# A change to a kernel

A Trainium2 kernel in raw Bass. Each change is traced through the code before it is run; then its result is given, and at the end why.

## The inputs

From the reference program:

~~~python
kernel_name = 'mk_cond_seq_d2_seqx_r2_1871d7'
~~~

The reference program's inputs, by name, type and shape:

~~~text
x: float32 [8, 512, 576]
cond_1152: float32 [8, 576]
L0_cond_W_qkv: float32 [576, 1728]
L0_cond_b_qkv: float32 [1728]
L0_cond_W_proj: float32 [576, 576]
L0_cond_b_proj: float32 [576]
L0_cond_W_fc1: float32 [576, 2304]
L0_cond_b_fc1: float32 [2304]
L0_cond_W_fc2: float32 [2304, 576]
L0_cond_b_fc2: float32 [576]
L0_cond_W_ada: float32 [576, 3456]
L0_cond_b_ada: float32 [3456]
L1_cond_P: float32 [576, 64]
L1_cond_W: float32 [2016, 576]
L1_cond_b: float32 [2016]
~~~

## The kernel

This version passes the check below. Parts that the changes do not touch are left out, as marked.

~~~python
import concourse.bass as bass
import numpy as np
from concourse import mybir
from contextlib import ExitStack
BATCH, TOKENS, C = 8, 512, 576
HEADS = 16
HD = C // HEADS
FF = 4 * C
RANK = 64
PAR = 128
KT = 4
REM = C - KT * PAR
HALF = C // 2
TT = TOKENS // PAR
# ... lines 15 to 20 left out
W_PARTS, A_PARTS = 2 * KT + 1, 2 * KT + 2
# ... lines 22 to 25 left out
FULL_PASSES = [(_w, _a, PAR) for _w, _a, _ in PASSES]
QK_COLS = 2 * C
QK_TILES = QK_COLS // PAR
RING = 4
# ... lines 30 to 39 left out
    return out
MOVES = {(s, p): 0 for s in range(RING) for p in range(2)}
MOVES_AFTER = []
for _t in range(QK_TILES):
    for _h, _k, _r, _n, _p in pieces(_t):
        MOVES[_h % RING, _t % 2] += 3
    MOVES_AFTER.append(dict(MOVES))
def last_tile(h):
# ... lines 48 to 75 stand in the diff
    if unit[0] in ("el", "rv"):
        return 0
    early = {"ln": True, "v": unit[1] == 0, "qk": unit[1] < EARLY_QK}[unit[0]]
    return 1 if early else 0
PBUF = [_n % 3 for _n in range(SLOTS - 4)] + [0, 1, 2, 1]
PBUF_BEFORE = [next(_n - _d for _d in range(1, SLOTS) if PBUF[(_n - _d) % SLOTS] == PBUF[_n]) for _n in range(SLOTS)]
def is_there(b, n):
    return not isinstance(b, int) or 0 <= b * SLOTS + n < BATCH * SLOTS
PARTS_AT = {n: [] for n in range(SLOTS)}
ENDS_AT = {n: [] for n in range(-2, SLOTS)}
POS, _uses = {}, 0
for _n, _u in FIRST_SLOT:
    _two = _u[0] in ("v", "qk", "p")
    _last = _n + (_two and _u not in IN_ONE_SLOT)
    for _part in range(2 if _two else 1):
        PARTS_AT[min(_n + _part, _last)].append((_u, _part))
    ENDS_AT[_last].append(_u)
# ... lines 93 to 96 left out
for _it in range(-1, BATCH + 1):
    for _n, _u in FIRST_SLOT:
# ... lines 99 to 101 left out
G_SHIFT = G_TABLE[1, FIRST_SLOT[0][1]] - G_ALL
assert G_ALL % 2 == 0 and G_SHIFT % 2 == 0
for _it in range(0, BATCH - 1):
    for _n, _u in FIRST_SLOT:
        if (_it, _u) in G_TABLE and (_it > 0 or shift(_u) > 0):
            assert G_TABLE[_it, _u] == _it * G_ALL + G_SHIFT + POS[_u]
def g_use(it, unit):
    return G_TABLE[it, unit] if isinstance(it, int) else it * G_ALL + (G_SHIFT + POS[unit])
def g_bank(it, unit):
    return (G_TABLE[it, unit] if isinstance(it, int) else POS[unit]) % 2
def build(nc, x, cond_t, w_ada, b_ada, w_qk, b_qk, w_v, b_v, w_proj, b_proj, w_fc1, b_fc1, w_fc2,
# ... lines 113 to 116 left out
    def sem(name):
        return every.enter_context(nc.semaphore(name))
# ... lines 119 to 123 left out
        engine.nop(nofuse=True)
    with every:
        PB = [every.enter_context(nc.psum_tensor(f"bank{i}", [PAR, 512], fp32)) for i in range(8)]
        ident = sb(every, "ident", [PAR, PAR])
        adaT = sb(every, "adaT", [PAR, 4, KT + 1, BATCH])
# ... lines 129 to 178 left out
        STAGES = [(src, dst, n, t) for src, dst, n in SPLITS for t in range(KT + 1)]
        PROJ = 2 * (KT + 1)
        xb = x.rearrange("b (t p) c -> b p t c", p=PAR)
        def load_x(engine, b, tt):
            engine.dma_start(xln[:, tt, :].unsqueeze(1), xb[bass.ds(b, 1), :, tt, :].rearrange("o p c -> p o c")).then_inc(x_in[tt], 16)
# ... lines 184 to 190 left out
        def invert(pool, b, part):
# ... lines 192 to 195 left out
            pool.tensor_scalar(rstd[:, 0, first:end], mv[:, first:end, 1], LN_EPS, None, ALU.add).then_inc(rstd_step, 1)
            pool.wait_ge(rstd_step, done + 1)
            pool.tensor_tensor(rstd[:, 1, first:end], rstd[:, 0, first:end], mhalf[:, first:end], ALU.pow).then_inc(rstd_step, 1)
        def normalise(dve, b, tt):
            dve.wait_ge(rstd_step, 4 * b + (4 if tt == TT - 1 else 2))
            dve.tensor_scalar(xln[:, tt, :], xln[:, tt, :], mv[:, tt, 0:1], rstd[:, 1, tt:tt + 1],
                              ALU.subtract, ALU.mult).then_inc(ln_norm, 1)
        with nc.Block() as block:
            @block.sync
            def _(sp):
# ... lines 206 to 222 left out
            def _(pool):
# ... lines 224 to 236 left out
                for i, (src, dst, n, t) in enumerate(STAGES):
# ... lines 238 to 243 left out
                    if i == 2:
                        for part in INVERT_AT.values():
                            invert(pool, 0, part)
            @block.scalar
            def _(act):
                act.wait_ge(cond_in, 16)
                act.activation(siluT[:, :, :], cond[:, :, :], ACT.Silu).then_inc(silu_done, 1)
                for i, (src, dst, n, t) in enumerate(STAGES):
                    rows = PAR if t < KT else REM
                    act.wait_ge(stage_in[i % 3], 16 * (i // 3 + 1))
                    act.activation(dst[0:rows, t if t < KT else 2 * KT, :], stage[i % 3][0:rows, 0:n], ACT.Copy).then_inc(hi_done, 1)
                act.wait_ge(hi_done, len(STAGES))
                act.activation(wlast[0:REM, :], f32(wp[0:REM, 2 * KT, :]), ACT.Copy).then_inc(wlast_done, 1)
            @block.vector
            def _(dve):
# ... lines 259 to 263 left out
                for t in range(KT + 1):
                    dve.tensor_scalar(bvb[:, t, :], bvb[:, t, :], bv[:, t:t + 1], None, ALU.mult).then_inc(bvb_done, 1)
# ... lines 266 to 273 left out
                def split_lo(i):
                    src, dst, n, t = STAGES[i]
                    dve.wait_ge(hi_done, i + 1)
                    if t < KT:
                        dve.tensor_tensor(dst[:, KT + t, :], stage[i % 3][:, 0:n], f32(dst[:, t, :]), ALU.subtract).then_inc(lo_done, 1)
                    else:
                        dve.tensor_tensor(dst[REM:PAR, 2 * KT, :], stage[i % 3][0:REM, 0:n], f32(dst[0:REM, 2 * KT, :]), ALU.subtract).then_inc(lo_done, 1)
                dve.wait_ge(bada_in, 16)
                for i, (c0, n) in enumerate(ADA_CHUNKS):
                    dve.wait_ge(ada_mm, i + 1)
                    dve.tensor_tensor(ada[:, c0:c0 + n], PB[i % 2][0:BATCH, 0:n], bada[:, c0:c0 + n], ALU.add).then_inc(ada_rows, 1)
# ... lines 285 to 290 left out
                for j in range(4):
                    for rows, f0, f1 in ((PAR, 0, KT), (REM, KT, KT + 1)):
                        dve.tensor_scalar(adaT[0:rows, j, f0:f1, :],
                                          PB[4][0:rows, 40 * j + 8 * f0:40 * j + 8 * f1].rearrange("p (f b) -> p f b", b=BATCH),
                                          float(j % 2), None, ALU.add).then_inc(adaT_done, 1)
# ... lines 296 to 298 left out
                for half in range(2):
                    dve.tensor_tensor(beff[:, half * HALF:(half + 1) * HALF], PB[2 + half][:, 0:HALF],
                                      bproj[:, half * HALF:(half + 1) * HALF], ALU.add).then_inc(beff_done, 1)
# ... lines 302 to 308 left out
            def _(pe):
# ... lines 310 to 342 left out
        hT = sb(acts, "hT", [PAR, A_PARTS, TOKENS], fp32r)
        vv = sb(acts, "vv", [PAR, TT, HEADS, 2 * HD + 1], fp32r)
# ... lines 345 to 363 left out
        pick = sb(acts, "pick", [PAR, HEADS])
        lower = sb(acts, "lower", [RANK, HEADS])
        scaled = carry[0:RANK, BLOCKS * BATCH:BLOCKS * BATCH + 2 * RANK]
        wrot = sb(acts, "wrot", [PAR, KT + 1, PAR])
        small = sb(acts, "small", [RANK, 7])
        minus1, inv, less1, twice, shifted, placed, factor = (small[:, i:i + 1] for i in range(7))
        G, M, S, O = PB[0:2], PB[2:4], PB[4:6], PB[6]
# ... lines 371 to 377 stand in the diff
        moved = {(s, p): sem(f"moved{s}{p}") for s in range(RING) for p in range(2)}
        m_full, m_read, mT, mrow_done = sem("m_full"), sem("m_read"), sem("mT"), sem("mrow_done")
        mrow_in = [sem("mrow_in0"), sem("mrow_in1")]
        s_full, exp_f, exp_hi, p_lo, pv = sem("s_full"), sem("exp_f"), sem("exp_hi"), sem("p_lo"), sem("pv")
        ot_done, oT, recip_done, o_read, o_norm = sem("ot_done"), sem("oT"), sem("recip_done"), sem("o_read"), sem("o_norm")
        early_moved = sem("early_moved")
        ax_full, ax_free = sem("ax_full"), sem("ax_free")
# ... lines 385 to 395 left out
        def run_phases(engine, slot, between=None):
# ... lines 397 to 401 left out
        def pivot_matrix(phase, h):
            return lu[h % 2] if phase else chol[h % 2]
        def has_next(b):
            return not isinstance(b, int) or 0 <= b < BATCH - 1
        def units(b, named):
            return [u for u in named if not isinstance(b, int) or (b, u) in G_TABLE]
        def v_use(b, half, tt):
            return g_use(b - shift(("v", half, tt)), ("v", half, tt))
        with nc.Block() as block:
            @block.sync
            def _(sp):
                for key in MOVES:
                    sp.sem_inc(moved[key], 16)
                sp.wait_ge(fixed, CONSTANTS)
                def load_wrot(b, i):
                    cols = bass.ds((RV * b + i) * PAR, PAR)
                    sp.dma_start(wrot[:, 0:KT, :], w_rot[0:KT * PAR, cols].rearrange("(k p) n -> p k n", p=PAR)).then_inc(wrot_in, 16)
# ... lines 419 to 425 stand in the diff
                            load_wrot(b + (i + 1) // RV, (i + 1) % RV)
                    for _, t in [u for u in units(b, ENDS_AT[n]) if u[0] == "qk"]:
                        bt = b + shift(("qk", t))
                        sp.wait_ge(g_free, g_use(b, ("qk", t)) + 3)
                        seen = set()
                        for h, is_k, r, rows, p0 in pieces(t):
                            if h not in seen:
                                if is_there(bt, TT * (h - RING)):
                                    sp.wait_ge(s_full, bt * SLOTS + TT * (h - RING + 1))
                                seen.add(h)
                            hi, lo = qkhi[t % 2][p0:p0 + rows, :], qklo[t % 2][p0:p0 + rows, :]
                            dst = (ks if is_k else qs)[h % RING]
                            for j, part in enumerate((hi, hi, lo) if is_k else (hi, lo, hi)):
                                sp.dma_start(f32(dst[j * HD + r:j * HD + r + rows, :]), f32(part)).then_inc(moved[h % RING, t % 2], 16)
                run(sp, slot)
            @block.gpsimd
            def _(pool):
# ... lines 443 to 449 left out
                def pick_rows(b, phase):
                    pool.wait_ge(row_ready, b * HEADS + 1 + phase)
                    alone(pool)
                    first = (b - phase * (BATCH // 2)) * HEADS
                    pool.tensor_copy(pick[:, :], ident[:, bass.ds(first, HEADS)]).then_inc(picked, 1)
                    pool.tensor_copy(lower[:, :], below[:, bass.ds(first, HEADS)]).then_inc(picked, 1)
                def cholesky_step(b, h):
                    base = (b * HEADS + h) * CHOLESKY_OPS + 1
                    old, new = chol[h % 2][0:RANK, :], chol[(h + 1) % 2][0:RANK, :]
                    pool.wait_ge(g_free, g_use(b, ("el", h)) + 3)
# ... lines 460 to 463 left out
                    pool.tensor_tensor(placed[:, :], prow[:, 0:1], pick[0:RANK, h:h + 1], ALU.mult).then_inc(elim, 1)
                    pool.wait_ge(elim, base + 2)
                    alone(pool)
                    pool.tensor_scalar(factor[:, :], old[:, 0:1], inv[:, :], lower[:, h:h + 1], ALU.mult, ALU.mult).then_inc(elim, 1)
                    pool.tensor_tensor(dcol[:, :], dcol[:, :], placed[:, :], ALU.add).then_inc(elim, 1)
                    pool.wait_ge(elim, base + 4)
                    alone(pool)
                    pool.tensor_scalar(scaled[:, 1:2 * RANK], prow[:, 1:2 * RANK], factor[:, :], None, ALU.mult).then_inc(elim, 1)
                    pool.tensor_copy(new[:, 2 * RANK - 1:2 * RANK], factor[:, :]).then_inc(elim, 1)
                    pool.wait_ge(elim, base + 6)
                    pool.tensor_tensor(new[:, 0:2 * RANK - 1], old[:, 1:2 * RANK], scaled[:, 1:2 * RANK], ALU.add).then_inc(elim, 1)
                    pool.wait_ge(elim, base + 7)
                    pool.sem_inc(row_ready, 1)
                def turn_to_signs():
# ... lines 478 to 480 left out
                    pool.tensor_tensor(chol[0][0:RANK, RANK:2 * RANK], chol[0][0:RANK, RANK:2 * RANK], ident[0:RANK, 0:RANK],
                                       ALU.add).then_inc(elim, 1)
                    pool.wait_ge(elim, base + 2)
                    alone(pool)
                    pool.tensor_scalar(lu[0][0:RANK, :], chol[0][0:RANK, 0:RANK], invroot[:, :], None, ALU.mult).then_inc(elim, 1)
# ... lines 486 to 488 left out
                def sign_step(b, h):
                    base = ((b - BATCH // 2) * HEADS + h) * SIGN_OPS + SIGNS
                    old, new = lu[h % 2][0:RANK, :], lu[(h + 1) % 2][0:RANK, :]
                    pool.wait_ge(g_free, g_use(b, ("el", h)) + 3)
# ... lines 493 to 495 left out
                    pool.tensor_scalar(twice[:, :], prow[:, 0:1], 0.0, 2.0, ALU.is_ge, ALU.mult).then_inc(elim, 1)
                    pool.tensor_scalar(less1[:, :], prow[:, 0:1], -1.0, None, ALU.add).then_inc(elim, 1)
                    pool.wait_ge(elim, base + 2)
                    pool.tensor_tensor(shifted[:, :], less1[:, :], twice[:, :], ALU.add).then_inc(elim, 1)
                    pool.tensor_tensor(placed[:, :], twice[:, :], pick[0:RANK, h:h + 1], ALU.mult).then_inc(elim, 1)
# ... lines 501 to 505 left out
                    pool.tensor_scalar(factor[:, :], old[:, 0:1], inv[:, :], lower[:, h:h + 1], ALU.mult, ALU.mult).then_inc(elim, 1)
                    pool.wait_ge(elim, base + 7)
                    alone(pool)
                    pool.tensor_scalar(scaled[:, 1:RANK], prow[:, 1:RANK], factor[:, :], None, ALU.mult).then_inc(elim, 1)
                    pool.wait_ge(elim, base + 8)
                    pool.tensor_tensor(new[:, 0:RANK - 1], old[:, 1:RANK], scaled[:, 1:RANK], ALU.add).then_inc(elim, 1)
# ... lines 512 to 517 left out
                def load_residual(b):
                    if not isinstance(b, int) or b < BATCH - 1:
                        pool.wait_ge(g_full, g_use(b, ("ln", KT)) + 1)
# ... lines 521 to 523 left out
                    pool.dma_start(xln[:, :, :].unsqueeze(1), xb[bass.ds(b, 1)].rearrange("o p t c -> p o t c")).then_inc(r_in, 16)
                    if not isinstance(b, int) or b >= 1:
                        pool.wait_ge(g_free, g_use(b, ("p", TT - 1, 1)) + 3)
                    pool.dma_start(gate[:, :], ada_d[bass.ds(b, 1), 2 * C:3 * C].partition_broadcast(PAR)).then_inc(gate_in, 16)
                def divide(b, n):
                    h = (n // TT - 1) % HEADS
                    pool.wait_ge(o_read, b * HEADS + n // TT + 1)
# ... lines 531 to 534 left out
                    else:
                        if h == EARLY and (not isinstance(b, int) or b >= 1):
                            pool.wait_ge(g_full, g_use(b, ("tr", TT - 1)) + 1)
                        head = oo[:, :, h * HD:(h + 1) * HD]
                    pool.tensor_tensor(head, oraw[h % 2][:, :, :], recip[h % 2][:, :].unsqueeze(2).to_broadcast([PAR, TT, HD]), ALU.mult).then_inc(o_norm, 1)
                def add_x(b, it, qt):
                    pool.wait_ge(r_in, 16 * (b + 1))
                    pool.wait_ge(g_free, g_use(it, ("p", qt, 1)) + 3)
                    pool.tensor_tensor(xln[:, qt, :], xln[:, qt, :], xo[qt % 2][:, :], ALU.add).then_inc(xo_done, 1)
                    pool.wait_ge(xo_done, b * TT + qt + 3)
                    pool.dma_start(x1b[bass.ds(b, 1), :, qt, :].rearrange("o p c -> p o c"), xln[:, qt, :].unsqueeze(1)).then_inc(x1_out[qt], 16)
                def slot(b, n, phase):
                    if n % TT == 3 and is_there(b, n - TT):
                        divide(b, n)
                    for _, qt, half in [u for u in units(b, ENDS_AT.get(n - 2, [])) if u[0] == "p"]:
                        if half == 1:
                            add_x(b - 1, b, qt)
                    if n == 0 and is_there(b, 0):
                        pick_rows(b, phase)
                    if n in STEP_SLOT and is_there(b, 0):
                        (sign_step if phase else cholesky_step)(b, STEP_SLOT[n])
                    if n in INVERT_AT and has_next(b):
                        invert(pool, b + 1, INVERT_AT[n])
                    if n in LOAD_AT and has_next(b):
                        load_next_x(b + 1, LOAD_AT[n])
                    if n == RESIDUAL_SLOT and is_there(b, 0):
                        load_residual(b)
                run_phases(pool, slot, turn_to_signs)
                for tt in range(TT):
                    pool.wait_ge(x1_out[tt], 16 * BATCH)
            @block.scalar
            def _(act):
# ... lines 567 to 579 stand in the diff
                    act.activation(vv[:, tt, 8 * half:8 * half + 8, 0:HD], G[g_bank(it, u)][:, 0:HALF].rearrange("p (h d) -> p h d", d=HD), ACT.Copy).then_inc(v_hi, 1)
                def qk_his(it, t):
                    u = ("qk", t)
                    b = it + shift(u)
                    act.wait_ge(g_full, g_use(it, u) + 1)
                    for (ring, parity), total in MOVES.items():
                        if parity == t % 2 and total:
                            before = MOVES_AFTER[t - 2][ring, parity] if t >= 2 else 0
                            act.wait_ge(moved[ring, parity], b * (16 * total) + 16 * (before + 1))
                    act.activation(qkhi[t % 2][:, :], G[g_bank(it, u)][:, :], ACT.Identity, bias=bqk[:, t:t + 1]).then_inc(qk_hi, 1)
                def a_his(it, qt):
                    u = ("tr", qt)
                    g = g_bank(it, u)
                    act.wait_ge(ax_full, (it - 1) * TT + qt + 1)
                    act.activation(aT[:, 0:KT, :], XA, ACT.Copy).then_inc(a_hi, 1)
                    act.wait_ge(g_full, g_use(it, u) + 1)
                    act.activation(aT[0:REM, 2 * KT, :], G[g][0:REM, 0:PAR], ACT.Copy).then_inc(a_hi, 1)
                    act.activation(aT[REM:PAR, 2 * KT, :], G[g][0:REM, 0:PAR], ACT.Copy).then_inc(a_hi, 1)
                def probabilities(b, n):
# ... lines 599 to 601 left out
                    act.activation(phi[PBUF[n]][:, :], S[n % 2][:, :], ACT.Exp, scale=SCALE).then_inc(exp_hi, 1)
                    if is_there(b, n - 2):
                        act.wait_ge(p_lo, b * SLOTS + n - 1)
                    act.activation(pf[n % 2][:, :], S[n % 2][:, :], ACT.Exp, scale=SCALE).then_inc(exp_f, 1)
                def take_o(b, n):
                    ho = b * HEADS + n // TT - 1
                    act.wait_ge(pv, b * SLOTS + n)
                    act.wait_ge(oT, ho + 1)
                    act.activation(ots[(n // TT - 1) % 2][:, :], O[0:2 * HD + 1, :], ACT.Copy).then_inc(ot_done, 1)
                def copy_mrow(b, h):
                    act.wait_ge(mT, b * HEADS + h + 1)
                    if is_there(b, TT * (h - 2)):
                        act.wait_ge(mrow_in[h % 2], b * (8 * HEADS) + 16 * (h // 2))
                    act.activation(mrow[h % 2][:, :], XM, ACT.Copy).then_inc(mrow_done, 1)
                def move_mrow(b, h):
                    act.wait_ge(mrow_done, b * HEADS + h + 2)
                    act.dma_start(f32(qs[h % RING][MROW:MROW + 1, :]), f32(mrow[h % 2][:, :])).then_inc(mrow_in[h % 2], 16)
                def move_early(b):
                    act.wait_ge(o_norm, b * HEADS + EARLY + 2)
                    if not isinstance(b, int) or b >= 1:
                        act.wait_ge(g_full, g_use(b, ("tr", TT - 1)) + 1)
                    act.activation(oo[:, :, 0:EARLY * HD], early[:, :, :], ACT.Copy).then_inc(early_moved, 1)
                def slot(b, n):
# ... lines 625 to 632 left out
                    if n == EARLY_SLOT and is_there(b, 0):
                        move_early(b)
                    for u in units(b, ENDS_AT.get(n - ACT_LAG, [])):
                        if u[0] == "ln":
# ... lines 637 to 639 left out
                        if u[0] == "qk":
                            qk_his(b, u[1])
                        if u[0] == "tr":
# ... lines 643 to 645 left out
            def _(dve):
                for i in range(RING):
                    dve.memset(f32(ks[i][:, :]), 1.0).then_inc(fixed, 1)
                dve.memset(f32(vv[:, :, :, :]), 1.0).then_inc(fixed, 1)
                dve.memset(f32(hT[REM:PAR, A_PARTS - 1, :]), 0.0).then_inc(fixed, 1)
                dve.memset(f32(aT[REM:PAR, A_PARTS - 1, :]), 1.0).then_inc(fixed, 1)
                dve.memset(wrot[REM:PAR, KT, :], 0.0).then_inc(fixed, 1)
# ... lines 653 to 667 stand in the diff
                def v_los(it, half, tt):
                    u = ("v", half, tt)
                    dve.wait_ge(v_hi, (it + shift(u)) * (2 * TT) + TT * half + tt + 1)
                    heads = vv[:, tt, 8 * half:8 * half + 8, :]
                    dve.tensor_tensor(heads[:, :, HD + 1:2 * HD + 1], G[g_bank(it, u)][:, 0:HALF].rearrange("p (h d) -> p h d", d=HD),
                                      f32(heads[:, :, 0:HD]), ALU.subtract).then_inc(g_free, 1)
                def qk_los(it, t):
                    u = ("qk", t)
                    dve.wait_ge(qk_hi, (it + shift(u)) * QK_TILES + t + 1)
                    dve.scalar_tensor_tensor(qklo[t % 2][:, :], G[g_bank(it, u)][:, :], bqk[:, t:t + 1], f32(qkhi[t % 2][:, :]),
                                             ALU.add, ALU.subtract).then_inc(g_free, 1)
                def a_los(it, qt):
                    g = g_bank(it, ("tr", qt))
# ... lines 681 to 683 left out
                    dve.tensor_tensor(aT[0:REM, A_PARTS - 1, :], G[g][0:REM, 0:PAR], f32(aT[0:REM, 2 * KT, :]),
                                      ALU.subtract).then_inc(g_free, 1)
                def gated(it, qt, half):
# ... lines 687 to 691 left out
                    dve.wait_ge(g_full, g_use(it, u) + 1)
                    dve.tensor_tensor(xo[qt % 2][:, cols], G[g_bank(it, u)][:, 0:HALF], gate[:, cols], ALU.mult).then_inc(g_free, 1)
                def take_row(it, h, phase):
                    u, width = ("el", h), pivot_matrix(phase, h).shape[1]
                    dve.wait_ge(g_full, g_use(it, u) + 1)
                    dve.tensor_copy(prow[:, 0:width], G[g_bank(it, u)][0:RANK, 0:width]).then_inc(g_free, 1)
                def take_rotation(it, i):
                    u = ("rv", i)
                    dve.wait_ge(g_full, g_use(it, u) + 1)
                    dve.tensor_copy(vT[:, bass.ds(RV * it + i, 1), :],
                                    G[g_bank(it, u)][:, 0:BATCH].unsqueeze(1)).then_inc(g_free, 1)
                def row_max(b, m):
                    dve.wait_ge(m_full, b * SLOTS + m + 1)
                    if m % TT == 0 and is_there(b, m - 2 * TT):
                        dve.wait_ge(mT, b * HEADS + m // TT - 1)
# ... lines 707 to 713 left out
                def read_o(b, n):
                    ho, i = b * HEADS + n // TT - 1, (n // TT - 1) % 2
# ... lines 716 to 719 left out
                    pair = view[:, :, 0:2 * (HD + 1)].rearrange("p t (two d) -> p t d two", two=2)[:, :, 0:HD, :]
                    dve.wait_ge(recip_done, ho + 1)
                    dve.tensor_reduce(oraw[i][:, :, :], pair, AX.X, ALU.add).then_inc(o_read, 1)
                def slot(b, n, phase):
                    if is_there(b, n + MAX_LEAD - 1):
                        row_max(b, n + MAX_LEAD - 1)
                    if is_there(b, n):
# ... lines 727 to 735 stand in the diff
                        if u[0] == "v":
                            v_los(b, u[1], u[2])
                        if u[0] == "qk":
                            qk_los(b, u[1])
                        if u[0] == "tr":
# ... lines 741 to 746 stand in the diff
                            take_rotation(b, u[1])
                    if n in STAT_AT and has_next(b):
                        statistics(dve, b + 1, STAT_AT[n])
                    if n in LN_NORM_AT and has_next(b):
                        normalise(dve, b + 1, LN_NORM_AT[n])
                run_phases(dve, slot)
            @block.tensor
            def _(pe):
                pe.sem_inc(oT, 2)
                pe.wait_ge(fixed, CONSTANTS)
                def halves(part, passes):
# ... lines 758 to 760 left out
                def transpose_x(it, f):
                    rows = PAR if f < KT else REM
                    u = ("ln", f)
                    pe.wait_ge(g_free, g_use(it, u) + 1)
                    alone(pe)
                    for tt in range(TT):
                        if f == 0:
                            pe.wait_ge(ln_norm, (it + 1) * TT + tt + 1)
                        mm = pe.transpose(G[g_bank(it, u)][0:rows, tt * PAR:(tt + 1) * PAR], xln[:, tt, f * PAR:f * PAR + rows], ident[:, :])
                    mm.then_inc(g_full, 1)
# ... lines 771 to 776 stand in the diff
                                       wv[0:rows, w, half * HALF:(half + 1) * HALF], start=first, stop=last)
                    if part == 1:
                        mm.then_inc(g_full, 1)
# ... lines 780 to 786 stand in the diff
                        mm = pe.matmul(G[g_bank(it, u)][:, :], wqk[0:rows, w, t * PAR:(t + 1) * PAR], hT[0:rows, a, :],
                                       start=first, stop=last)
                    if part == 1:
                        mm.then_inc(g_full, 1)
                def transpose_out(it, qt):
                    u = ("tr", qt)
                    g = g_bank(it, u)
                    if qt == 0:
                        pe.wait_ge(o_norm, it * HEADS + 2)
                        pe.wait_ge(early_moved, it)
                    pe.wait_ge(o_read, it * HEADS + (TR_SLOT[qt] // TT + 1 if is_there(it, 0) else 1))
                    if is_there(it, TR_SLOT[qt] + 5):
                        pe.wait_ge(mrow_done, it * HEADS + (TR_SLOT[qt] + 5) // TT + 2)
# ... lines 800 to 802 left out
                    pe.wait_ge(g_free, g_use(it, u) + 1)
                    alone(pe)
                    pe.transpose(G[g][0:REM, 0:PAR], oo[:, qt, KT * PAR:C], ident[:, :]).then_inc(g_full, 1)
                def project(it, qt, half, part):
                    u = ("p", qt, half)
                    cols = slice(half * HALF, (half + 1) * HALF)
                    bank = G[g_bank(it, u)][:, 0:HALF]
                    if part == 0:
                        pe.wait_ge(g_free, g_use(it, u) + 1)
                        if half == 0:
                            pe.wait_ge(ax_free, (it - 1) * TT + qt + 1)
                            pe.wait_ge(g_free, g_use(it, ("tr", qt)) + 3)
                    for (w, a, rows), first, last in halves(part, FULL_PASSES):
                        weights = wlast[:, cols] if last else wp[0:rows, w, cols]
                        mm = pe.matmul(bank, aT[0:rows, a, :], weights, start=first, stop=last)
                    if part == 1:
                        mm.then_inc(g_full, 1)
                def broadcast_row(it, h, phase):
                    u, matrix = ("el", h), pivot_matrix(phase, h)
                    pe.wait_ge(g_free, g_use(it, u) + 1)
                    pe.wait_ge(picked, 2 * it + 2)
                    pe.wait_ge(row_ready, it * HEADS + h + 1 + phase)
                    alone(pe)
                    pe.matmul(G[g_bank(it, u)][:, 0:matrix.shape[1]], pick[:, h:h + 1].to_broadcast([PAR, PAR]), matrix[:, :],
                              start=True, stop=True).then_inc(g_full, 1)
                def rotation_rows(it, i):
                    u = ("rv", i)
                    pe.wait_ge(g_free, g_use(it, u) + 1)
                    pe.wait_ge(wrot_in, (RV * it + i) * 32 + 32)
                    alone(pe)
                    for t in range(KT + 1):
                        mm = pe.matmul(G[g_bank(it, u)][:, 0:BATCH], wrot[:, t, :], siluT[:, t, :], start=(t == 0), stop=(t == KT))
                    mm.then_inc(g_full, 1)
                def scores_for_max(b, m):
                    h, bm = m // TT % HEADS, b + m // SLOTS
# ... lines 838 to 846 left out
                def transpose_max(b, h):
                    pe.wait_ge(m_read, b * SLOTS + TT * (h + 1) + 2)
                    pe.wait_ge(mrow_done, b * HEADS + h + 1)
                    if is_there(b, TT * (h - 3)):
                        pe.wait_ge(o_read, b * HEADS + h - 1)
                    pe.transpose(XM, negm[h % 2][:, :], ident[:, :]).then_inc(mT, 1)
                def scores(b, m):
                    h, kt = m // TT % HEADS, m % TT
                    if kt == 0:
                        pe.wait_ge(mrow_in[h % 2], b * (8 * HEADS) + 16 * (m // TT // 2 + 1))
# ... lines 857 to 860 left out
                def values(b, n):
                    h, kt = n // TT, n % TT
                    if kt == 0:
                        pe.wait_ge(ot_done, b * HEADS + h + 1)
                    if h % 8 == 0:
                        pe.wait_ge(g_free, v_use(b, h // 8, kt) + 3)
# ... lines 867 to 870 left out
                def transpose_o(b, n):
                    ho, i = b * HEADS + n // TT - 1, (n // TT - 1) % 2
                    pe.wait_ge(ot_done, ho + 2)
                    pe.wait_ge(o_read, ho + 1)
                    if is_there(b, n + 3):
                        pe.wait_ge(mrow_done, b * HEADS + (n + 3) // TT + 2)
                    for _, qt in [u for u in units(b, ENDS_AT[n - 2] if n > 1 else []) if u[0] == "tr"]:
# ... lines 878 to 882 left out
                def slot(b, n, phase):
# ... lines 884 to 891 left out
                    for u, part in PARTS_AT[n]:
                        if not units(b, [u]):
                            continue
                        if u[0] == "ln":
# ... lines 896 to 898 left out
                        if u[0] == "qk":
                            qk_tile(b, u[1], part)
                        if u[0] == "tr":
# ... lines 902 to 904 left out
                        if u[0] == "el":
                            broadcast_row(b, u[1], phase)
                        if u[0] == "rv":
# ... lines 908 to 937 left out
        def chunk_normalise(dve, n, tt):
            dve.wait_ge(rstd2_step, 2 * (n * CT + tt) + 2)
            dve.tensor_scalar(xa[:, :], xa[:, :], mv2[:, 0:1], rstd2[:, 1:2], ALU.subtract, ALU.mult).then_inc(ln2, 1)
        def chunk_invert(pool, n, tt):
# ... lines 942 to 944 left out
            pool.tensor_scalar(rstd2[:, 0:1], mv2[:, 1:2], LN_EPS, None, ALU.add).then_inc(rstd2_step, 1)
# ... lines 946 to 973 left out
        WS = []
# ... lines 975 to 986 left out
        with nc.Block() as block:
            @block.sync
            def _(sp):
# ... lines 990 to 1000 left out
            def _(pool):
                def load(n):
                    src, _, _, rows = WS[n]
# ... lines 1004 to 1018 left out
            def _(act):
                for n, (src, hi, lo, rows) in enumerate(WS):
                    act.wait_ge(wst_in[n % NS], 16 * (n // NS + 1))
                    act.activation(hi, wst[n % NS][0:rows, :], ACT.Copy).then_inc(whi, 1)
            @block.vector
            def _(dve):
# ... lines 1025 to 1029 left out
                step(dve.tensor_scalar(upper[0:RANK, :], below[:, :], 2.0, 1.0, ALU.mult, ALU.add))
# ... lines 1031 to 1037 left out
                for b in range(2):
                    half = slice(b * RANK, (b + 1) * RANK)
                    dve.memset(same[half, half], 1.0).then_inc(skew_set, 1)
                    for j in range(2):
                        rows = slice(j * RANK, (j + 1) * RANK)
                        dve.tensor_tensor(skew[half, :, half].rearrange("p q (k two) -> p two k q", two=2)[:, j, :, :],
                                          vT[rows, :, :].rearrange("p k (q two) -> p two k q", two=2)[:, b, :, :],
                                          upper[rows, :].rearrange("p (k two) -> p two k", two=2)[:, j, :].unsqueeze(2).to_broadcast([RANK, BLOCKS, PAIRS]),
                                          ALU.mult).then_inc(skew_set, 1)
                dve.wait_ge(skew_set, 8)
                step(dve.tensor_tensor(y1[:, :, :], skew[:, :, :], skew[:, :, :], ALU.mult))
                dve.tensor_reduce(sq_sum[:, :], y1[:, :, :], AX.X, ALU.add).then_inc(rmm_in, 1)
                chunk_statistics(dve, 0, 0)
                step(dve.tensor_tensor(su[0:RANK, :], scol[:, :], invroot[:, :], ALU.mult))
                step(dve.tensor_copy(su[RANK:PAR, :], su[0:RANK, :]))
                dve.wait_ge(ut_mm, 1)
                for half in range(2):
                    dve.tensor_scalar(UT[:, half * HALF:(half + 1) * HALF], PB[6 + half][:, 0:HALF], su[:, 0:1], None, ALU.mult).then_inc(ut_done, 1)
# ... lines 1056 to 1061 left out
                step(dve.tensor_scalar(half_of[:, :, :], over[:, :, :], -0.5, 1.0, ALU.mult, ALU.add))
                n = SQUARINGS
                while n > 1:
                    n //= 2
                    step(dve.tensor_tensor(half_of[:, 0:n, :], half_of[:, 0:n, :], half_of[:, n:2 * n, :], ALU.mult))
                step(dve.tensor_tensor(skew[:, :, :], skew[:, :, :], half_of[:, 0, :].unsqueeze(2).to_broadcast(SQ), ALU.mult))
                dve.tensor_scalar(nskew[:, :, :], skew[:, :, :], -1.0, None, ALU.mult).then_inc(rmm_in, 1)
# ... lines 1069 to 1074 left out
                def series(out, c0, c1, c2, c3):
                    step(dve.tensor_scalar(flat(out), flat(y1), c1, None, ALU.mult))
                    step(dve.scalar_tensor_tensor(out=flat(out), in0=flat(y2), scalar=c2, in1=flat(out), op0=ALU.mult, op1=ALU.add))
                    if c3:
                        step(dve.scalar_tensor_tensor(out=flat(out), in0=flat(y3), scalar=c3, in1=flat(out), op0=ALU.mult, op1=ALU.add))
                    step(dve.tensor_scalar(flat(RT), flat(eye8), c0, None, ALU.mult))
                    step(dve.tensor_tensor(flat(out), flat(out), flat(RT), ALU.add))
# ... lines 1082 to 1087 left out
                step(dve.tensor_tensor(flat(ev), flat(ev), PB[6][:, :], ALU.add))
                step(dve.tensor_copy(flat(R), flat(od)))
                series(od, c[1], c[3], c[5], 0.0)
                dve.tensor_tensor(flat(od), flat(od), PB[7][:, :], ALU.add).then_inc(rmm_in, 1)
                dve.wait_ge(rmm, 7)
                dve.tensor_tensor(flat(R), flat(ev), PB[5][:, :], ALU.add).then_inc(sq_done, 1)
                dve.tensor_tensor(flat(RT), flat(ev), PB[5][:, :], ALU.subtract).then_inc(sq_done, 1)
                dve.sem_inc(sq_done, 2)
                with dve.Fori(0, SQUARINGS) as k:
                    dve.wait_ge(sq_done, 4 * k + 4)
                    dve.tensor_copy(take[:, :], over[:, bass.ds(k, 1), :].rearrange("p o b -> p (o b)")).then_inc(take_set, 1)
                    dve.wait_ge(take_set, k + 1)
                    for g, batches in enumerate(GROUPS):
# ... lines 1101 to 1104 left out
                        for m, bank in ((R, PB[2 * g]), (RT, PB[2 * g + 1])):
# ... lines 1106 to 1121 left out
            def _(pe):
# ... lines 1123 to 1176 left out
        Y, F, G = PB[0:4], PB[4:6], PB[6:8]
        EXTRAS = {1: ("t", 0), 2: ("z", 0), 3: ("o", 0), 4: ("t", 1), 5: ("z", 1), 6: ("o", 1), 9: ("ln", 0), 13: ("ln", 1)}
        STATS_AT, NORM_AT = {6: 0, 11: 1}, {7: 0, 12: 1}
        K_POS = {("t", 0): 0, ("z", 0): 2, ("o", 0): 3, ("t", 1): 5, ("z", 1): 7, ("o", 1): 8, ("ln", 0): 10, ("ln", 1): 12}
# ... lines 1181 to 1207 left out
        with nc.Block() as block:
            @block.sync
            def _(sp):
                sp.wait_ge(padded, PADS)
                def load_xa(n, tt):
                    if tt == 1:
                        sp.wait_ge(k_full, k_use(n - 1, ("ln", 0)) + 2)
                    elif not isinstance(n, int) or n >= 1:
                        sp.wait_ge(k_full, k_use(n - 2, ("ln", 1)) + 2)
                    return xa[:, :].unsqueeze(1)
                def chunk(b, j):
                    n = b * NC + j
                    bn, first = (b, (j + 1) * CT) if j + 1 < NC else (b + 1, 0)
                    if chunk_exists(n + 1) and chunk_exists(n):
                        sp.dma_start(load_xa(n + 1, 0), x1c[bass.ds(bn, 1), :, first, :].rearrange("o p c -> p o c")).then_inc(xa_in, 16)
                    if j == 0 and chunk_exists(n):
# ... lines 1224 to 1228 left out
                        sp.dma_start(gate2[:, :], ada_d[bass.ds(b, 1), 5 * C:6 * C].partition_broadcast(PAR)).then_inc(gate2_in, 16)
# ... lines 1230 to 1233 left out
                        sp.dma_start(ecur[:, 0:KT, :].unsqueeze(1), e_d[bass.ds(b, 1), :, 0:KT * RANK].rearrange("o p (f e) -> p o f e", e=RANK)).then_inc(e_in, 16)
                        sp.dma_start(ecur[0:REM, KT, :].unsqueeze(1), e_d[bass.ds(b, 1), 0:REM, KT * RANK:(KT + 1) * RANK].rearrange("o p e -> p o e")).then_inc(e_in, 16)
                    if chunk_exists(n - 1):
                        bp, jp = (b, j - 1) if j else (b - 1, NC - 1)
                        sp.wait_ge(out_done, 2 * CT * n)
                        sp.dma_start(outc[bass.ds(bp, 1), :, jp * CT:(jp + 1) * CT, :].rearrange("o p t c -> p o t c"), xs[:, :, :].unsqueeze(1)).then_inc(xs_out, 16)
                        sp.wait_ge(xs_out, 16 * n)
                        alone(sp)
                    if chunk_exists(n):
                        sp.dma_start(xs[:, :, :].unsqueeze(1), x1c[bass.ds(b, 1), :, j * CT:(j + 1) * CT, :].rearrange("o p t c -> p o t c")).then_inc(xs_in, 16)
                    if chunk_exists(n + 1):
                        sp.dma_start(load_xa(n + 1, 1), x1c[bass.ds(bn, 1), :, first + 1, :].rearrange("o p c -> p o c")).then_inc(xa_in, 16)
                run_chunks(sp, chunk)
            @block.gpsimd
            def _(pool):
                def chunk(b, j):
                    n = b * NC + j
                    if chunk_exists(n - 1):
                        for k in range(2 * CT):
# ... lines 1253 to 1256 left out
                            pool.tensor_tensor(xs[:, tt, cols], xs[:, tt, cols], yg[k % 2], ALU.add).then_inc(x2_done, 1)
                    if j == 0 and chunk_exists(n):
                        pool.wait_ge(gate2_in, 32 * (b + 1))
                        pool.tensor_tensor(gb2[:, :], gate2[:, :], gb2[:, :], ALU.mult).then_inc(gb2_done, 1)
# ... lines 1261 to 1263 left out
                    if chunk_exists(n):
                        pool.wait_ge(xs_in, 16 * (n + 1))
                        for tt in range(CT):
                            pool.tensor_tensor(xs[:, tt, :], xs[:, tt, :], gb2[:, :], ALU.add).then_inc(xs_biased, 1)
# ... lines 1268 to 1271 left out
            def _(act):
                def chunk(b, j):
                    n = b * NC + j
                    for ft in range(FT):
                        m = n * FT + ft
                        if chunk_exists(n):
# ... lines 1278 to 1280 left out
                            act.activation(ghi[ft % 2][:, :], F[ft % 2][:, 0:CH], ACT.Gelu_apprx_tanh, bias=b1[:, ft:ft + 1]).then_inc(gelu_hi, 1)
                            act.activation(F[ft % 2][:, 0:CH], F[ft % 2][:, 0:CH], ACT.Gelu_apprx_tanh, bias=b1[:, ft:ft + 1]).then_inc(gelu_f, 1)
                        unit = EXTRAS.get(ft - 1)
                        if unit and unit[0] == "z" and extra_exists(n, unit):
                            act.wait_ge(k_full, k_use(n, unit) + 1)
                            for row in (0, RANK):
                                act.activation(dz_high[row:row + RANK, :], G[K_POS[unit] % 2][0:RANK, 0:PAR], ACT.Copy).then_inc(dz_hi, 1)
                        if unit and unit[0] == "ln" and extra_exists(n, unit):
# ... lines 1289 to 1292 left out
                            act.activation(h[:, 0:KT, span], main[:, :].rearrange("p (f t) -> p f t", t=PAR), ACT.Copy).then_inc(h_hi, 1)
                            act.wait_ge(mod_done, i * (KT + 1) + KT + 1)
                            act.activation(h[0:REM, 2 * KT, span], rest[0:REM, 0:PAR], ACT.Copy).then_inc(h_hi, 1)
                            act.activation(h[REM:PAR, 2 * KT, span], rest[0:REM, 0:PAR], ACT.Copy).then_inc(h_hi, 1)
                run_chunks(act, chunk)
            @block.vector
            def _(dve):
# ... lines 1300 to 1312 left out
                def gated(bp, n):
                    dve.wait_ge(fc2_mm, (n + 1) * FT)
                    dve.wait_ge(gate2_in, 32 * (bp + 1))
                    for k in range(2 * CT):
# ... lines 1317 to 1319 left out
                        dve.tensor_tensor(yg[k % 2], Y[k][:, 0:HALF], gate2[:, k % 2 * HALF:(k % 2 + 1) * HALF], ALU.mult).then_inc(y_read, 1)
                def modulate(it, bn, tt):
                    unit = ("ln", tt)
                    for f in range(KT + 1):
                        rows, bank = (PAR, G[K_POS[unit] % 2]) if f < KT else (REM, G[(K_POS[unit] + 1) % 2])
                        at = bank[0:rows, f % KT * PAR:(f % KT + 1) * PAR]
                        if f in (0, KT):
                            dve.wait_ge(k_full, k_use(it, unit) + f // KT + 1)
                        dve.tensor_scalar(at, at, adaT[0:rows, 3, f, bass.ds(bn, 1)], adaT[0:rows, 2, f, bass.ds(bn, 1)],
                                          ALU.mult, ALU.add).then_inc(mod_done, 1)
# ... lines 1330 to 1338 left out
                def take(it, unit):
# ... lines 1340 to 1342 left out
                    if kind == "t":
                        if tt == 0:
                            dve.wait_ge(x2_done, 2 * CT * it)
                        dve.tensor_copy(x2T[:, 0:KT, :], G[pos % 2][:, :].rearrange("p (f t) -> p f t", t=PAR)).then_inc(k_free, 1)
                        dve.wait_ge(k_full, use + 2)
                        dve.tensor_copy(x2T[0:REM, KT, :], G[(pos + 1) % 2][0:REM, 0:PAR]).then_inc(k_free, 1)
# ... lines 1349 to 1352 left out
                    else:
                        for half in range(2):
# ... lines 1355 to 1357 left out
                            dve.tensor_tensor(xs[:, tt, cols], xs[:, tt, cols], G[(pos + half) % 2][:, 0:HALF], ALU.add).then_inc(k_free, 1)
# ... lines 1359 to 1384 left out
            def _(pe):
# ... lines 1386 to 1404 left out
                def extra(b, j, unit):
# ... lines 1406 to 1436 left out
                    else:
                        for half in range(2):
                            pe.wait_ge(k_free, use + 2)
                            alone(pe)
                            bank, cols = (here, there)[half][:, 0:HALF], slice(half * HALF, (half + 1) * HALF)
                            pe.matmul(bank, dz_high[:, :], U2[:, cols], start=True, stop=False)
                            pe.matmul(bank, dz_low[:, :], U2[:, cols], start=False, stop=True).then_inc(k_full, 1)
                def chunk(b, j):
                    n = b * NC + j
                    for ft in range(FT):
                        if chunk_exists(n) and ft + 1 < FT:
                            fc1(n * FT + ft + 1, ft + 1, h2T[j % 2])
                        if ft + 1 == FT and chunk_exists(n + 1):
                            pe.wait_ge(k_free, k_use(n, ("ln", 1)) + 4)
# ... lines 1451 to 1456 left out
def lay_out(inputs):
    def get(name):
        return np.asarray(inputs[name])
# ... lines 1460 to 1505 left out
~~~

## The check

Each version is built for the chip and then run in the instruction-level simulator with its race detector on. The run must end, and the outputs must be finite and agree with the reference within bounds. A version can fail by a data race, a semaphore race, a deadlock, NaN or inf, wrong values, a read of memory that it has not written, or a refusal by the build. The simulator fills memory that was never written with NaN and refuses most reads of bytes that still belong to an earlier tile.

## Change 1, to the kernel above

~~~diff
--- before.py
+++ after.py
@@ -48,28 +48,30 @@
     return -(-2 * HD * (h + 1) // PAR) - 1
 SLOTS = TT * HEADS
 EARLY_QK = 3
-FIRST_SLOT = [(0, ("v", 1, 0)), (2, ("v", 1, 1)), (4, ("qk", 3)), (6, ("v", 1, 2)), (7, ("tr", 0)), (9, ("p", 0, 0)),
-              (11, ("p", 0, 1)), (11, ("tr", 1)), (12, ("qk", 4)), (14, ("p", 1, 0)), (15, ("qk", 5)), (17, ("p", 1, 1)),
-              (19, ("tr", 2)), (20, ("v", 1, 3)), (21, ("p", 2, 0)), (22, ("p", 2, 1)), (23, ("tr", 3)), (24, ("qk", 6)),
-              (26, ("p", 3, 0)), (28, ("p", 3, 1)), (31, ("qk", 7)), (36, ("qk", 8)), (41, ("ln", 0)), (42, ("ln", 1)),
-              (43, ("ln", 2)), (44, ("ln", 3)), (45, ("ln", 4)), (48, ("qk", 0)), (50, ("v", 0, 0)), (52, ("qk", 1)),
-              (54, ("v", 0, 1)), (57, ("v", 0, 2)), (59, ("qk", 2)), (61, ("v", 0, 3)), (10, ("rv", 0)), (18, ("rv", 1)), (30, ("rv", 2)), (56, ("rv", 3))]
+FIRST_SLOT = [(1, ("v", 1, 0)), (3, ("qk", 3)), (6, ("v", 1, 1)), (7, ("tr", 0)), (9, ("qk", 4)), (11, ("p", 0, 0)),
+              (12, ("rv", 0)), (13, ("p", 0, 1)), (14, ("qk", 5)), (15, ("tr", 1)), (17, ("p", 1, 0)), (18, ("p", 1, 1)),
+              (19, ("tr", 2)), (21, ("p", 2, 0)), (22, ("p", 2, 1)), (23, ("tr", 3)), (25, ("qk", 6)), (26, ("p", 3, 0)),
+              (28, ("p", 3, 1)), (30, ("v", 1, 2)), (31, ("v", 1, 3)), (34, ("qk", 7)), (36, ("rv", 1)), (38, ("qk", 8)),
+              (41, ("ln", 0)), (42, ("ln", 1)), (43, ("ln", 2)), (45, ("ln", 3)), (46, ("ln", 4)), (47, ("rv", 2)),
+              (49, ("v", 0, 0)), (50, ("qk", 0)), (53, ("qk", 1)), (55, ("v", 0, 1)), (56, ("rv", 3)), (57, ("qk", 2)),
+              (59, ("v", 0, 2)), (62, ("v", 0, 3))]
 RV = 4
-BROADCAST_SLOT = {h: TT * h + 1 for h in range(HEADS)} | {0: 2, 10: 40, 11: 46}
+BROADCAST_SLOT = {h: TT * h + 1 for h in range(HEADS)}
 FIRST_SLOT = sorted(FIRST_SLOT + [(_n, ("el", _h)) for _h, _n in BROADCAST_SLOT.items()], key=lambda at: (at[0], at[1][0] != "el"))
-IN_ONE_SLOT = [("v", 1, 2), ("v", 1, 3), ("p", 0, 1), ("p", 1, 0), ("p", 2, 0), ("p", 2, 1)]
+IN_ONE_SLOT = [("v", 1, 2), ("v", 0, 0), ("v", 0, 1), ("v", 0, 3), ("p", 0, 0), ("p", 0, 1), ("p", 1, 0), ("p", 2, 0), ("p", 2, 1), ("p", 3, 1)]
 TR_SLOT = [_n for _n, _u in FIRST_SLOT if _u[0] == "tr"]
+FIRST_OF_H = [u for _, u in FIRST_SLOT if u[0] == "qk" and u[1] < EARLY_QK or u[0] == "v" and u[1] == 0][0]
 assert all(_n % TT == TT - 1 for _n in TR_SLOT)
 MAX_LEAD = 10
-LOAD_AT = {16: 0, 23: 1, 27: 2, 33: 3}
-STAT_AT = {20: 0, 27: 1, 31: 2, 36: 3}
-INVERT_AT = {33: (0, 3), 37: (3, 4)}
-LN_NORM_AT = {34: 0, 35: 1, 37: 2, 39: 3}
+LOAD_AT = {18: 0, 23: 1, 27: 2, 32: 3}
+STAT_AT = {21: 0, 26: 1, 30: 2, 35: 3}
+INVERT_AT = {31: (0, 3), 36: (3, 4)}
+LN_NORM_AT = {32: 0, 34: 1, 38: 2, 39: 3}
 RESIDUAL_SLOT = 48
 EARLY = 5
-EARLY_SLOT = 28
+EARLY_SLOT = 38
 ACT_LAG, DVE_LAG = 1, 1
-STEP_SLOT = {(38 if _h == 9 else TT * _h + 3): _h for _h in range(HEADS)}
+STEP_SLOT = {BROADCAST_SLOT[_h] + 1: _h for _h in range(HEADS)}
 def shift(unit):
     if unit[0] in ("tr", "p"):
         return -1
@@ -371,7 +373,7 @@
         OW = 2 * HD + 2
         X, XM, XA = PB[7][:, 0:TT * OW], PB[7][0:TT, 0:PAR], PB[7][:, :].rearrange("p (f t) -> p f t", t=PAR)
         CONSTANTS = RING + 5
-        modulated, hT_hi = sem("modulated"), sem("hT_hi")
+        hT_hi = sem("hT_hi")
         g_full, g_free = sem("g_full"), sem("g_free")
         v_hi = sem("v_hi")
         qk_hi = sem("qk_hi")
@@ -419,7 +421,7 @@
                     sp.dma_start(wrot[0:REM + 1, KT, :], w_rot[KT * PAR:C + 1, cols]).then_inc(wrot_in, 16)
                 load_wrot(0, 0)
                 def slot(b, n):
-                    for _, i in [u for u in units(b, ENDS_AT.get(n - 2, [])) if u[0] == "rv"]:
+                    for _, i in [u for u in units(b, ENDS_AT[n]) if u[0] == "rv"]:
                         if not isinstance(b, int) or RV * b + i + 1 < RV * BATCH:
                             sp.wait_ge(g_full, g_use(b, ("rv", i)) + 1)
                             alone(sp)
@@ -567,13 +569,13 @@
                 act.sem_inc(ot_done, 1)
                 act.sem_inc(mrow_done, 1)
                 def hT_his(it, f):
-                    act.wait_ge(modulated, (it + 1) * (KT + 1) + f + 1)
-                    bank = G[g_bank(it, ("ln", f))]
-                    if f < KT:
-                        act.activation(hT[:, f, :], bank[:, :], ACT.Copy).then_inc(hT_hi, 1)
-                    else:
-                        act.activation(hT[0:REM, 2 * KT, :], bank[0:REM, :], ACT.Copy).then_inc(hT_hi, 1)
-                        act.activation(hT[REM:PAR, 2 * KT, :], bank[0:REM, :], ACT.Copy).then_inc(hT_hi, 1)
+                    rows = PAR if f < KT else REM
+                    bank = G[g_bank(it, ("ln", f))][0:rows, :]
+                    grow, add = (adaT[0:rows, j, f, bass.ds(it + 1, 1)] for j in (1, 0))
+                    act.wait_ge(g_full, g_use(it, ("ln", f)) + 1)
+                    for dst in (hT[:, f, :],) if f < KT else (hT[0:REM, 2 * KT, :], hT[REM:PAR, 2 * KT, :]):
+                        act.activation(dst, bank, ACT.Identity, bias=add, scale=grow).then_inc(hT_hi, 1)
+                    act.activation(bank, bank, ACT.Identity, bias=add, scale=grow).then_inc(hT_hi, 1)
                 def v_his(it, half, tt):
                     u = ("v", half, tt)
                     act.wait_ge(g_full, g_use(it, u) + 1)
@@ -653,15 +655,9 @@
                 dve.sem_inc(g_free, 2)
                 dve.sem_inc(m_read, 2)
                 dve.sem_inc(o_read, 1)
-                def modulate(it, f):
-                    rows = PAR if f < KT else REM
-                    bank = G[g_bank(it, ("ln", f))][0:rows, :]
-                    dve.wait_ge(g_full, g_use(it, ("ln", f)) + 1)
-                    dve.tensor_scalar(bank, bank, adaT[0:rows, 1, f, bass.ds(it + 1, 1)], adaT[0:rows, 0, f, bass.ds(it + 1, 1)],
-                                      ALU.mult, ALU.add).then_inc(modulated, 1)
                 def hT_los(it, f):
                     rows = PAR if f < KT else REM
-                    dve.wait_ge(hT_hi, (KT + 2) * (it + 1) + (f + 1 if f < KT else KT + 2))
+                    dve.wait_ge(hT_hi, (2 * KT + 3) * (it + 1) + (2 * f + 2 if f < KT else 2 * KT + 3))
                     part = hT[0:rows, KT + f if f < KT else A_PARTS - 1, :]
                     hi = hT[0:rows, f if f < KT else 2 * KT, :]
                     dve.tensor_tensor(part, G[g_bank(it, ("ln", f))][0:rows, :], f32(hi), ALU.subtract).then_inc(g_free, 1)
@@ -727,9 +723,6 @@
                         p_los(b, n)
                     if n % TT == 2 and is_there(b, n - TT):
                         read_o(b, n)
-                    for u in units(b, ENDS_AT[n]):
-                        if u[0] == "ln":
-                            modulate(b, u[1])
                     for u in units(b, ENDS_AT.get(n - DVE_LAG, [])):
                         if u[0] == "ln":
                             hT_los(b, u[1])
@@ -741,6 +734,7 @@
                             a_los(b, u[1])
                         if u[0] == "p":
                             gated(b, u[1], u[2])
+                    for u in units(b, ENDS_AT[n]):
                         if u[0] == "el":
                             take_row(b, u[1], phase)
                         if u[0] == "rv":
@@ -771,6 +765,8 @@
                 def v_tile(it, half, tt, part):
                     u = ("v", half, tt)
                     if part == 0:
+                        if u == FIRST_OF_H:
+                            pe.wait_ge(g_free, g_use(it, ("ln", KT)) + 3)
                         pe.wait_ge(g_free, g_use(it, u) + 1)
                     for (w, a, rows), first, last in halves(part, FULL_PASSES):
                         mm = pe.matmul(G[g_bank(it, u)][:, 0:HALF], hT[0:rows, a, tt * PAR:(tt + 1) * PAR],
@@ -780,7 +776,7 @@
                 def qk_tile(it, t, part):
                     u = ("qk", t)
                     if part == 0:
-                        if t == 0:
+                        if u == FIRST_OF_H:
                             pe.wait_ge(g_free, g_use(it, ("ln", KT)) + 3)
                         pe.wait_ge(g_free, g_use(it, u) + 1)
                     for (w, a, rows), first, last in halves(part, FULL_PASSES):
~~~

### Trace

1. The hunks in order.
 - Schedule tables: new `FIRST_SLOT`, `BROADCAST_SLOT` and `IN_ONE_SLOT`. `STEP_SLOT` is one after each broadcast. `LOAD_AT`, `STAT_AT`, `INVERT_AT` and `LN_NORM_AT` move, `EARLY_SLOT` becomes 38, `FIRST_OF_H` is new.
 - Semaphore `modulated` is dropped.
 - sync: the next `wrot` load is handled at `ENDS_AT[n]`, not two slots later.
 - scalar: `hT_his` applies scale and bias itself, then rewrites the G bank in place.
 - vector: `modulate` goes, the `hT_hi` wait is rescaled, and `el`/`rv` are taken at `ENDS_AT[n]` after the lagged units.
 - tensor: the wait for a finished `hT` moves to `FIRST_OF_H`.

2. Is `hT_his` ordered with its producer and consumer? It waits `g_full` at `g_use(ln f)+1`, the count `modulate` used to wait for. For f<4 it issues two increments (hi, bank); for f=4 it issues three. One iteration gives 4·2+3 = 11 = 2·KT+3. The vector wait is 11·(it+1)+2f+2: with it=-1, f=0 that is 2, f=3 is 8; f=4 gives 11, and at it=0, f=0 it is 13. Each is the increment of the in-place write, so the subtraction sees the modulated bank. These values match.

3. Can the in-place write overtake the earlier reads of the bank? All are ScalarE instructions with no wait between them, and the one that writes the bank reads the same `bank` view as those before it. Each element is written at the address it was read from. VectorE touches the bank only after the last increment, and TensorE reuses it only after `g_free`. There is no bank conflict.

4. Operands: `adaT[0:rows, j, f, ds]` is [rows,1] on the bank's partitions. The order `(1, 0)` gives `grow` from j=1, which had 1.0 added (`float(j % 2)`), and `add` from j=0; this is the removed `ALU.mult, ALU.add`. ScalarE takes per-partition scale and bias. `adaT` was written in an earlier Block. The PSUM write is fp32, and hi and bank come from the same affine, so lo is still the rounding remainder.

5. Does `hT` get overwritten while still read? The last readers for the current batch are v(1,3) at 31–32 and qk8 at 38–39; ln0 is at 41. TensorE completes in issue order, so `g_full` for ln0 follows qk8. The first reader of the new `hT` is v(0,0) at 49, which is `FIRST_OF_H`: qk0 is at 50. Its wait `g_use(ln,4)+3` covers all lo parts, and qk0 follows on the same queue. The moved wait covers it.

6. `g_free` is one counter, so VectorE must free uses in numbering order. Taking `el`/`rv` without lag would break that if a two-slot unit begun at n-1 ended in an el or rv slot n. Two-slot spans: 1–2, 3–4, 6–7, 9–10, 14–15, 18–19, 25–26, 26–27, 31–32, 34–35, 38–39, 50–51, 53–54, 57–58, 59–60. el slots are 1, 5, …, 61; rv slots 12, 36, 47, 56. No span ends on any of them. Just before rv0 is p(0,0) at 11, before rv2 ln4 at 46, before rv3 v(0,1) at 55: one slot each, freed by the lagged loop before rv. In shared slots 1, 9, 13, 17, 21, 25, 41, 45, 49, 53, 57 the sort key puts el first. v(0,2) ending at 60 is freed at 61 before el15. The order holds.

7. Can TensorE and VectorE block each other? A use waits for the one two before. Samples: el9 waits v(1,1), freed at 8; p(0,1) at 13 waits rv0, freed at 12; rv2 at 47 waits ln3, freed at 46; qk2 at 57 waits rv3, freed at 56. In slot 57 `el` needs v(0,1), freed at 56. All these come in an earlier slot, so no cycle appears.

8. Bank parity: the assertion needs even `G_SHIFT`. Iteration -1 holds 5 ln + 4 v + 3 qk = 12 uses; iteration 0 lacks 4 tr + 8 p = 12. `G_SHIFT` is 0, and all missing units sit before ln at 41, so the position assertion holds for early units at iteration 0 as well.

9. The elimination chain: broadcast h at 4h+1, take_row same slot, Pool step at 4h+2, next broadcast at 4h+5 after `row_ready`. Step 15 is at 62; `pick_rows` at slot 0 waits on it and broadcast 0 at slot 1 waits `picked`. `prow` is rewritten only after that chain. This closes.

10. `wrot`: sync waits for rv's `g_full` before the next load, so its reader has finished. Could sync be stuck behind qk moves? qk7's moves need `s_full` 44 and precede rv1's reload; rv2 runs at 47. qk8 needs 48 before the load for rv3 at 56. Both arrive in time.

11. Moved-tile deadlines, with maxima apparently ten slots ahead (the call is left out): head 5 at slot 10 needs qk3, freed at 5; head 10 at 30 needs qk6, freed at 27; head 12 at 38 needs qk7, freed at 36; next head 0 at 54 needs qk0, freed at 52. Sync takes heads in ascending order, so head 12 needs only `s_full` 36. The reuse wait in `qk_his` for qk5 at 16 needs qk3's moves, `s_full` 16. No cycle.

12. `vv`: v(1,2) and v(1,3) are freed at 31 and 33, values need them at 34 and 35 and wait explicitly. v(0,0) at 49 rewrites heads whose values ended at 31. `v_hi` order stays half 0 then half 1, tt ascending.

13. `xln`: add_x falls in slots 15, 21, 24, 30; loads in 18, 23, 27, 32; statistics in 21, 26, 30, 35; inverts in 31 and 36; normalise in 32, 34, 38, 39; ln at 41; residual at 48 after ln4 at 46. Each stage follows its supplier.

14. `tr` at 15 keeps residue 3, so the PB[7] turn-taking by `mrow_done` and `transpose_o` keeps its form. p(0,1) at 13 and p(1,1) at 18–19 precede tr1 and tr2 in TensorE order, so `aT` is free. Move_early at 38 precedes the next batch's tr0; divide's guard on `early` is in left-out lines.

15. The riskiest change is unlagged `el`/`rv` against one `g_free` counter; the slot spans of step 6 and the lagged loop placed first close it. No fault was found; left-out lines keep some doubt. The forecast is that the version should pass.

Verdict before the run: it passes the check (chance of passing: 82 in 100).

### Result

The version passed the check. It also gave the right result on a Trainium2 chip.

## Why change 1 passed

A near version failed with a data race:

~~~text
PsumBankConflict: PSUM bank conflict (core 0): PE WRITE(bank0) and the earlier DVE READ(bank0) both use PSUM bank 0, partitions 0-31, and nothing orders them: the earlier instruction is DVE instruction #108 and engine PE is only synchronized with DVE instructions through #107.
[cut]
~~~

From that version to this one:

~~~diff
--- before.py
+++ after.py
@@ -54,5 +54,5 @@
               (28, ("p", 3, 1)), (30, ("v", 1, 2)), (31, ("v", 1, 3)), (34, ("qk", 7)), (36, ("rv", 1)), (38, ("qk", 8)),
               (41, ("ln", 0)), (42, ("ln", 1)), (43, ("ln", 2)), (45, ("ln", 3)), (46, ("ln", 4)), (47, ("rv", 2)),
-              (49, ("v", 0, 0)), (50, ("qk", 0)), (52, ("qk", 1)), (55, ("v", 0, 1)), (56, ("rv", 3)), (57, ("qk", 2)),
+              (49, ("v", 0, 0)), (50, ("qk", 0)), (53, ("qk", 1)), (55, ("v", 0, 1)), (56, ("rv", 3)), (57, ("qk", 2)),
               (59, ("v", 0, 2)), (62, ("v", 0, 3))]
 RV = 4
@@ -724,9 +724,4 @@
                     if n % TT == 2 and is_there(b, n - TT):
                         read_o(b, n)
-                    for u in units(b, ENDS_AT[n]):
-                        if u[0] == "el":
-                            take_row(b, u[1], phase)
-                        if u[0] == "rv":
-                            take_rotation(b, u[1])
                     for u in units(b, ENDS_AT.get(n - DVE_LAG, [])):
                         if u[0] == "ln":
@@ -740,4 +735,9 @@
                         if u[0] == "p":
                             gated(b, u[1], u[2])
+                    for u in units(b, ENDS_AT[n]):
+                        if u[0] == "el":
+                            take_row(b, u[1], phase)
+                        if u[0] == "rv":
+                            take_rotation(b, u[1])
                     if n in STAT_AT and has_next(b):
                         statistics(dve, b + 1, STAT_AT[n])
~~~

`g_free` is one counter for all uses of the two G banks, so `wait_ge(g_free, g_use(it, u) + 1)` means "the use two before is freed" only while VectorE frees uses in numbering order. That rule comes from the code.

The near version ran `take_row` before the lagged loop. `("qk", 3)` starts in slot 3, ends in slot 4 and is freed in slot 5, where `("el", 1)` is also taken. After 12 uses in iteration -1, qk3 is use 14, el1 use 15 and `("v", 1, 1)` use 16, so qk3 and v(1,1) share bank 0. v(1,1) waits for 17: the initial 2 plus 15 frees. With el1 freed first, el1 supplies the fifteenth, and TensorE may write bank 0 while qk3 is unread.

The message fits: a PE write and a DVE read of bank 0, with #108 outside what PE waited for. It names no unit, so this pair is likely.

Here `for u in units(b, ENDS_AT[n]):` for el and rv follows the lagged loop. The order alone would not cover qk1 at 52–53: el13, a later use, would be taken in slot 53 and qk1 freed in 54. Starting qk1 at 53 puts el13 first, because the sort key places el first. That half alone was not run.

The trace in hindsight. Step 6 decided it: it named the free order on `g_free`, listed the spans and found none ending in an el or rv slot. The recounted ends are 2, 4, 7, 10, 15, 19, 26, 27, 32, 35, 39, 51, 54, 58 and 60.

Step 7 is false in "el9 waits v(1,1), freed at 8". el9 is in slot 37 and its use two before is qk7, freed at 36; v(1,1) is two before el2, in slot 9. The conclusion stands.

Step 11 rested on a left-out call for the lead, and steps 13 and 14 partly on left-out lines; the passing run found no fault there.

To carry over. When consumers that free banks through one shared counter are moved or given different lags, list every multi-slot use's end against the slots of the unlagged uses, and check that frees happen in use-number order.
